# A change to a kernel

A Trainium2 kernel in raw Bass. Each change is traced through the code before it is run; then its result is given, and at the end why.

## The inputs

From the reference program:

~~~python
kernel_name = 'mk_flamingo_gated_d1_seqx_r4_9f9e9b'
~~~

The reference program's inputs, by name, type and shape:

~~~text
x: float32 [4, 1024, 256]
ctx_1024: float32 [4, 154, 256]
g_xattn: float32 [1]
g_ffn: float32 [1]
L0_xattn_Wq: float32 [256, 256]
L0_xattn_bq: float32 [256]
L0_xattn_Wk: float32 [256, 256]
L0_xattn_bk: float32 [256]
L0_xattn_Wv: float32 [256, 256]
L0_xattn_bv: float32 [256]
L0_xattn_Wo: float32 [256, 256]
L0_xattn_bo: float32 [256]
L0_ffn_W1: float32 [256, 1024]
L0_ffn_b1: float32 [1024]
L0_ffn_A1: float32 [3, 256, 8]
L0_ffn_B1: float32 [3, 8, 1024]
L0_ffn_R1: float32 [256, 3]
L0_ffn_W2: float32 [1024, 256]
L0_ffn_b2: float32 [256]
L0_ffn_A2: float32 [3, 1024, 8]
L0_ffn_B2: float32 [3, 8, 256]
L0_ffn_R2: float32 [1024, 3]
~~~

## The kernel

This version passes the check below. Parts that the changes do not touch are left out, as marked.

~~~python
from contextlib import ExitStack
import numpy as np
import concourse.bass as bass
from concourse import mybir
F32 = mybir.dt.float32
F32R = mybir.dt.float32r
ACT = mybir.ActivationFunctionType
ALU = mybir.AluOpType
AX = mybir.AxisListType
B, T, E, S, H = 4, 1024, 256, 154, 16
D = E // H
HID, NE, R = 1024, 3, 8
P = 128
CH = 512
UB = T // CH
TT = CH // P
FT = E // P
HT = HID // P
NG = H // 2
NQ = H // 4
SR = S - P
# ... lines 22 to 24 left out
KS = 96
KA = KS + 2
# ... lines 27 to 31 left out
        self.sem, self.per = sem, per
    def at(self, n, k=None):
        return self.per * n + (self.per if k is None else k)
def build(nc, x, ctx_in, wq, wkv, wo, w1, w2, a1, lora, tables, out):
    with ExitStack() as stack:
        def sb(name, shape, dt=F32):
            return stack.enter_context(nc.sbuf_tensor(name, shape, dt))
        def count(name, per):
            return Count(stack.enter_context(nc.semaphore(name)), per)
        x_ln = sb("x_ln", [P, TT, E])
        x1 = sb("x1", [P, 2, TT, E])
        xn = sb("xn", [P, TT, E])
# ... lines 44 to 49 left out
        heads_t = sb("heads_t", [P, NQ, 16, 32])
# ... lines 51 to 53 left out
        probs = sb("probs", [P, 8, CH])
        probs_r = sb("probs_r", [P, NQ, CH])
# ... lines 56 to 64 stand in the diff
        wq_hi, wq_lo = (sb(f"wq_{n}", [P, FT, E], F32R) for n in ("hi", "lo"))
        wkv_sb = sb("wkv_sb", [P, FT, 2 * E])
        wo_hi, wo_lo = (sb(f"wo_{n}", [P, NQ, E], F32R) for n in ("hi", "lo"))
# ... lines 68 to 70 left out
        lora_sb = sb("lora_sb", [LR, HID + E], F32R)
        km = sb("km", [KA, NG, 2, S], F32R)
        kr = sb("kr", [KA, NG, P], F32R)
# ... lines 74 to 80 stand in the diff
        ln_s = sb("ln_s", [P, 2, TT, 6])
# ... lines 82 to 87 stand in the diff
        gate = sb("gate", [P, 2])
        den = sb("den", [P, NQ, 16])
# ... lines 90 to 106 left out
        sin_k = cols(2 * D).rearrange("p (a d) -> p a d", a=2)
        bq_b, bk_b, bv_b, bo_b = cols(E), cols(E), cols(E), cols(E)
        g_b, mask = cols(2), cols(2)
# ... lines 110 to 115 stand in the diff
        tab_loaded = count("tab_loaded", 16)
        wkv_loaded = count("wkv_loaded", 16)
# ... lines 118 to 120 left out
        const_p = count("const_p", 1)
        const_v = count("const_v", 1)
# ... lines 123 to 131 stand in the diff
        q_ps, q_evac = count("q_ps", 2), count("q_evac", 2)
# ... lines 133 to 138 left out
        pv_ps, pv_t = count("pv_ps", NQ), count("pv_t", NQ)
# ... lines 140 to 145 left out
        w1_ps, w1_hi_s, w1_lo_s = count("w1_ps", HT), count("h_hi_s", HT), count("h_lo_s", HT)
        w2_ps = count("w2_ps", TT)
        g2_c, g2_v, g2_e = count("g2_c", TT), count("g2_v", 16), count("g2_e", 2)
# ... lines 149 to 158 stand in the diff
        flat_h = heads_t[:, :, :, :].rearrange("p a b c -> p (a b c)")
        x1_0, x1_1 = (x1[:, u, :, :].rearrange("p k e -> p (k e)") for u in range(UB))
# ... lines 161 to 206 left out
        def _(pool):
# ... lines 208 to 215 left out
            nc.gpsimd.memset(zs[:, :, :, NL:NL + 1].bitcast(F32), 1.0)
# ... lines 217 to 227 stand in the diff
                    ins = nc.gpsimd.tensor_tensor(x1[:, u, k], x1[:, u, k], bo_b, ALU.add)
# ... lines 229 to 232 left out
            def step(b, u, first=False, last=False):
                c = 2 * b + u
                pool.wait_ge(q_evac.sem, q_evac.at(c))
                nc.gpsimd.tensor_tensor(
                    q_rc.rearrange("p k (h d) -> p k h d", d=D), q_ev.rearrange("p k (h d) -> p k h d", d=D),
                    cos_q[:, u].unsqueeze(2).to_broadcast([P, TT, H, D]), ALU.mult).then_inc(q_cos.sem, 1)
# ... lines 239 to 264 left out
        def _(act):
            def copy(out_ap, in_ap, **kw):
                return nc.scalar.activation(out_ap, in_ap, ACT.Copy, **kw)
            def stage_high(n):
                act.wait_ge(w_loaded[n].sem, 16)
                copy(halves[n][0], staged[n]).then_inc(w_hi[n].sem, 1)
            def norm_hi(c, f2):
                act.wait_ge(o_norm.sem, o_norm.at(c, f2 + 1))
                copy(ns[:, 2 * f2:2 * f2 + 2, :, 0:D].rearrange("p g c d -> p (g c) d"),
                     heads_t[:, 2 * f2:2 * f2 + 2, :, 0:D].rearrange("p g c d -> p (g c) d")).then_inc(o_hi.sem, 1)
# ... lines 275 to 278 left out
            def store(b, u, e):
                act.wait_ge(y_out.sem, y_out.at(e))
                act.dma_start(out_d[b, u], x1[:, u]).then_inc(stored.sem, 16)
# ... lines 282 to 288 stand in the diff
                    act.wait_ge(stored.sem, stored.at(c - 2))
# ... lines 290 to 292 left out
                act.dma_start(x1[:, u], x_d[b, u]).then_inc(x1_loaded[u].sem, 16)
            def load_ctx(b, c):
                act.wait_ge(ln1_out.sem, ln1_out.at(c + 1))
                act.dma_start(ctx_sb[:, 0, :], ctx_in[b, 0:P]).then_inc(ctx_loaded.sem, 16)
                act.dma_start(ctx_sb[0:SR, 1, :], ctx_in[b, P:S]).then_inc(ctx_loaded.sem, 16)
            def xT_high(n, ps, hi_s, banks):
                for f in range(FT):
                    act.wait_ge(ps.sem, ps.at(n, f + 1))
                    copy(xT_hi[:, f, :], banks[:, f, :]).then_inc(hi_s.sem, 1)
# ... lines 302 to 307 stand in the diff
            def gate2_exp(e, pr):
                act.wait_ge(g2_v.sem, g2_v.at(e, 8 * pr + 2))
                nc.scalar.activation(zex[:, 0, 2 * pr:2 * pr + 2], zsh[:, 0, 2 * pr:2 * pr + 2],
                                     ACT.Exp).then_inc(g2_e.sem, 1)
            def gate2_copy(e, pr):
                act.wait_ge(z2T_ps.sem, z2T_ps.at(e, pr + 1))
                copy(zT[:, 256 * pr:256 * pr + 256], psO[0:LR, 0:256]).then_inc(z2T_s.sem, 1)
# ... lines 315 to 317 left out
            def gate1_copy(d):
                act.wait_ge(z1T_ps.sem, z1T_ps.at(d))
                copy(zT[:, :], psO[0:LR, :]).then_inc(z1T_s.sem, 1)
            def step(b, u, first=False, second=False, last=False):
                c = 2 * b + u
                d, e = c - 1, c - 2
# ... lines 324 to 331 stand in the diff
                for lo, done in ((0, q_hi), (64, q_hi2)):
# ... lines 333 to 348 stand in the diff
                if full:
                    gate2_copy(e, 1)
                if not first:
                    gate1_exp(d)
                    gate1_copy(d)
                    for m in range(7):
# ... lines 355 to 363 stand in the diff
                    relu(d, 7)
                reload(b, u, c, full)
                if u == 1 and not last:
# ... lines 367 to 370 left out
                for i, (kind, n) in enumerate(SCORE_STEPS):
                    act.wait_ge(sc_ps.sem, sc_ps.at(c, i + 1))
                    if kind == "rest":
                        dst = probs_r[:, n:n + 2, :]
                    else:
                        dst = probs[:, n % 8:n % 8 + 2, :]
# ... lines 377 to 396 stand in the diff
            with act.Fori(1, B - 1) as b:
                step(b, 0)
                step(b, 1)
            step(B - 1, 0)
# ... lines 401 to 406 stand in the diff
            gate2_copy(d - 1, 1)
# ... lines 408 to 418 left out
        def _(dve):
            V = nc.vector
            def statistics(which, src, c, stat, agg):
                for k in range(TT):
                    V.bn_stats(ln_s[:, which, k, :], src[:, k, :]).then_inc(stat.sem, 1)
                dve.wait_ge(stat.sem, stat.at(c))
# ... lines 425 to 442 stand in the diff
                i = step0
# ... lines 444 to 450 left out
                V.tensor_tensor(zsh[:, s, K], zc[:, s, K, NL:NL + NE],
                                zmax[:, s, K].unsqueeze(2).to_broadcast([P, nk, NE]), ALU.subtract).then_inc(v.sem, 1)
# ... lines 453 to 455 left out
                dve.wait_ge(e.sem, e.at(n, 1 if v is g1_v else k0 // 2 + 1))
# ... lines 457 to 479 left out
            def residual(d, u):
                for j in range(2):
                    dve.wait_ge(wo_ps.sem, wo_ps.at(d, j + 1))
                    if j == 0:
                        dve.wait_ge(xb_ready.sem, xb_ready.at(d))
                    V.scalar_tensor_tensor(out=x1[:, u, 2 * j:2 * j + 2, :],
                                           in0=psX[:, j, :].rearrange("p (k e) -> p k e", k=2),
                                           scalar=gate[:, 0:1], in1=x1[:, u, 2 * j:2 * j + 2, :],
                                           op0=ALU.mult, op1=ALU.add).then_inc(x1_s.sem, 1)
            def xT_low(c, hi_s, lo_s, banks):
                for f in range(FT):
                    dve.wait_ge(hi_s.sem, hi_s.at(c, f + 1))
                    V.tensor_tensor(xT_lo[:, f, :], banks[:, f, :], xT_hi[:, f, :].bitcast(F32),
                                    ALU.subtract).then_inc(lo_s.sem, 1)
            def q_bias(c):
                for j in range(2):
                    dve.wait_ge(q_ps.sem, q_ps.at(c, j + 1))
                    V.tensor_tensor(q_ev[:, 2 * j:2 * j + 2, :], psX[:, j, :].rearrange("p (k e) -> p k e", k=2),
                                    bq_b.unsqueeze(1).to_broadcast([P, 2, E]), ALU.add).then_inc(q_evac.sem, 1)
            def q_sine(c, u):
                dve.wait_ge(q_evac.sem, q_evac.at(c))
                for k in range(TT):
                    V.tensor_tensor(q_rs[:, k, :].rearrange("p (h s d) -> p h s d", s=2, d=D // 2),
                                    q_ev[:, k, :].rearrange("p (h s d) -> p h s d", s=2, d=D // 2)[:, :, ::-1, :],
                                    sin_q[:, u, k, :].rearrange("p (s d) -> p s d", s=2).unsqueeze(1)
                                    .to_broadcast([P, H, 2, D // 2]), ALU.mult).then_inc(q_sin.sem, 1)
            def q_sum(c):
# ... lines 507 to 527 stand in the diff
                    V.tensor_tensor(k_rs[:, a, :].rearrange("p (h s d) -> p h s d", s=2, d=D // 2),
                                    k_ev[:, a, :].rearrange("p (h s d) -> p h s d", s=2, d=D // 2)[:, :, ::-1, :],
                                    sin_k[:, a, :].rearrange("p (s d) -> p s d", s=2).unsqueeze(1)
                                    .to_broadcast([P, H, 2, D // 2]), ALU.mult).then_inc(k_rot.sem, 1)
                dve.wait_ge(k_rot.sem, k_rot.at(b, 3))
                V.tensor_tensor(k_rc, k_rc, k_rs, ALU.add).then_inc(k_rot.sem, 1)
                dve.wait_ge(k_rot.sem, k_rot.at(b, 4))
                kf = k_rc.rearrange("p a (g r) -> p (a g) r", r=32)
                kd = ks[:, :, :, :].rearrange("p a g r -> p (a g) r")
                V.tensor_copy(kd[:, :, 0:64].rearrange("p a (t r) -> p a t r", t=2),
                              kf.unsqueeze(2).to_broadcast([P, 2 * NG, 2, 32])).then_inc(k_split.sem, 1)
                dve.wait_ge(k_split.sem, k_split.at(b, 1))
                V.tensor_tensor(kd[:, :, 64:96], kf, kd[:, :, 0:32].bitcast(F32), ALU.subtract).then_inc(k_split.sem, 1)
# ... lines 541 to 558 stand in the diff
            def h_low(d, m):
                dve.wait_ge(w1_hi_s.sem, w1_hi_s.at(d, m + 1))
                V.scalar_tensor_tensor(out=h_lo[:, m, :], in0=psF[:, (m + 1) % 3, :], scalar=0.0,
                                       in1=h_hi[:, m, :].bitcast(F32), op0=ALU.max,
                                       op1=ALU.subtract).then_inc(w1_lo_s.sem, 1)
# ... lines 564 to 569 left out
            def copy_z2(d, k):
                dve.wait_ge(w2_ps.sem, w2_ps.at(d, k + 1))
                V.tensor_copy(zc[:, 0, k, :], psF[:, F_OF_K[k], E:W2N]).then_inc(g2_c.sem, 1)
            def gates2(d, pr):
                dve.wait_ge(g2_c.sem, g2_c.at(d, 2 * pr + 2))
                gates(0, g2_v, g2_e, d, 2 * pr, 2 * pr + 2, 8 * pr)
            def finish(d, u, k):
                dve.wait_ge(y_ps.sem, y_ps.at(d, k + 1))
                V.scalar_tensor_tensor(out=x1[:, u, k, :], in0=psF[:, F_OF_K[k], 0:E], scalar=gate[:, 1:2],
# ... lines 579 to 585 stand in the diff
                nv = ns[:, G2, :, :].rearrange("p g c r -> p (g c) r")
                dve.wait_ge(pv_t.sem, pv_t.at(c, 2 * f2 + 2))
                V.reciprocal(den[:, G2, :].rearrange("p g c -> p (g c)"), hv[:, :, DSEL]).then_inc(den_inv.sem, 1)
                dve.wait_ge(den_inv.sem, den_inv.at(c, f2 + 1))
                V.tensor_tensor(hv[:, :, 0:D], hv[:, :, 0:D],
                                den[:, G2, :].rearrange("p g c -> p (g c)").unsqueeze(2).to_broadcast([P, 32, D]),
                                ALU.mult).then_inc(o_norm.sem, 1)
            def head_back(c, f2):
# ... lines 594 to 597 left out
                V.tensor_tensor(nv[:, :, D:32], hv[:, :, 0:D], nv[:, :, 0:D].bitcast(F32),
                                ALU.subtract).then_inc(o_lo.sem, 1)
# ... lines 600 to 602 left out
            def gates1(d, meanwhile=None):
                dve.wait_ge(z1_ps.sem, z1_ps.at(d))
                V.tensor_copy(zc[:, 0], psO[:, 0:TT * ZC].rearrange("p (k z) -> p k z", z=ZC)).then_inc(g1_v.sem, 1)
                gates(0, g1_v, g1_e, d, 0, TT, 1, meanwhile)
# ... lines 607 to 617 stand in the diff
                full = not first and not second
# ... lines 619 to 621 left out
                q_bias(c)
# ... lines 623 to 654 stand in the diff
                    for n in ("wo", "a1", "lora1", "lora2"):
# ... lines 656 to 664 left out
                for i in range(0 if first else 1, 16):
                    reduce_max(c, i)
                    if not first:
                        if i in (4, 5):
# ... lines 669 to 693 stand in the diff
            V.memset(kr[:, :, :].bitcast(F32), 0.0).then_inc(const_v.sem, 1)
            V.memset(v_sb[:, :, :], 0.0).then_inc(const_v.sem, 1)
            V.memset(vr_sb[:, :, :], 0.0).then_inc(const_v.sem, 1)
            dve.wait_ge(const_v.sem, 5)
# ... lines 698 to 700 left out
            ins.then_inc(const_v.sem, 1)
            dve.wait_ge(gate_ready.sem, 1)
            V.tensor_scalar(bo_b, bo_b, gate[:, 0:1], None, ALU.mult).then_inc(gbo_ready.sem, 1)
# ... lines 704 to 710 left out
            d, e = LAST, LAST - 1
            head_blocks(d, 3)
# ... lines 713 to 725 stand in the diff
            gates2(e, 1)
# ... lines 727 to 742 left out
        def _(pe):
            mm = nc.tensor.matmul
            ident = ident_r[:, :].bitcast(F32)
            def tokens(k):
                return slice(P * k, P * k + P)
            def transpose_x(c, banks, src_s, ps):
                pe.wait_ge(src_s.sem, src_s.at(c))
                for f in range(FT):
                    for k in range(TT):
                        ins = nc.tensor.transpose(banks[:, f, tokens(k)], xn[:, k, P * f:P * f + P], ident)
# ... lines 753 to 758 stand in the diff
                                              ident[0:SR, 0:SR])
                ins.then_inc(ctxT_ps.sem, 1)
            def project_q(c, first):
                pe.wait_ge(xT_hi_s.sem, xT_hi_s.at(c))
                pe.wait_ge(xT_lo_s.sem, xT_lo_s.at(c))
# ... lines 764 to 774 left out
            def project_out(d, c, second):
# ... lines 776 to 780 left out
                for k in range(TT):
                    o_ps = psX[:, k // 2, E * (k % 2):E * (k % 2) + E]
                    n = 0
                    for w in (wo_hi, wo_lo):
                        for g in range(NQ):
                            ins = mm(o_ps, oT[:, g, tokens(k)], w[:, g, :], start=n == 0, stop=n == 7)
# ... lines 787 to 806 stand in the diff
                if second:
                    for n in ("w1", "w2a", "w2b", "a1", "lora1", "lora2"):
                        pe.wait_ge(w_lo[n].sem, 1)
                    pe.wait_ge(pv_t.sem, pv_t.at(d))
# ... lines 811 to 822 left out
            def hidden_main(d, m, second=False, parts=(0, 1)):
                if parts[0] == 0:
                    if m >= 3:
                        pe.wait_ge(w1_lo_s.sem, w1_lo_s.at(d, m - 2))
# ... lines 827 to 832 left out
            def hidden_lora(d, m):
                if m == 0:
                    pe.wait_ge(z1T_s.sem, z1T_s.at(d))
                mm(psF[:, (m + 1) % 3, :], lora_sb[:, P * m:P * m + P], zT[:, :], start=False, stop=True).then_inc(w1_ps.sem, 1)
# ... lines 837 to 856 stand in the diff
                    pe.wait_ge(qT_v.sem, qT_v.at(c, g // 2 - 1))
# ... lines 858 to 875 left out
            def out_tile(d, k):
                if k == 0:
                    pe.wait_ge(w1_hi_s.sem, w1_hi_s.at(d))
                    pe.wait_ge(w1_lo_s.sem, w1_lo_s.at(d))
# ... lines 880 to 882 left out
                for m in range(HT):
                    for a, w in ((h_hi, w2_hi), (h_lo, w2_hi), (h_hi, w2_lo)):
                        ins = mm(psF[:, F_OF_K[k], 0:W2N], a[:, m, tokens(k)], w[:, m, :], start=n == 0, stop=n == 23)
                        n += 1
# ... lines 887 to 895 stand in the diff
                ins.then_inc(z2T_ps.sem, 1)
            def out_lora(d, pr):
                pe.wait_ge(z2T_s.sem, z2T_s.at(d, pr + 1))
# ... lines 899 to 909 left out
            def scores(c, i):
# ... lines 911 to 915 left out
                for j in range(2):
                    o_ps = psX[:, 2 * (i % 2) + j, :]
                    if kind == "rest":
                        g = 2 * (n + j)
                        mm(o_ps, kr[:, g, :], qT[:, g, :], start=True, stop=False)
                        ins = mm(o_ps, kr[:, g + 1, :], qT[:, g + 1, :], start=False, stop=True)
                    else:
                        ins = mm(o_ps, km[:, n // 2, j, 0:P], qT[:, n // 2, :], start=True, stop=True)
                ins.then_inc(sc_ps.sem, 1)
            def values(c, g, first):
                pe.wait_ge(sc_exp.sem, sc_exp.at(c, PV_AFTER[g]))
                if g == 0:
# ... lines 928 to 959 stand in the diff
                    out_tile(e, 3)
                if first:
                    pe.wait_ge(q_evac.sem, q_evac.at(c))
                else:
# ... lines 964 to 971 stand in the diff
                    lora2_operand(e, 1)
# ... lines 973 to 990 left out
                if not last:
# ... lines 992 to 1002 stand in the diff
            pe.wait_ge(const_v.sem, 1)
            transpose_x(0, psF, ln1_out, xT_ps)
            ctx_transposed(0, ctx_0)
            step(0, 0, first=True)
# ... lines 1007 to 1009 left out
                step(b, 1)
# ... lines 1011 to 1018 stand in the diff
            out_lora(e, 0)
            transpose_x(d, psX[:, 2:4, :], ln2_out, x2T_ps)
# ... lines 1021 to 1037 left out
            lora2_operand(d, 1)
            out_lora(d, 1)
# ... lines 1040 to 1046 stand in the diff
    f = np.float32
    base = (np.arange(0, D, 2, dtype=f) + f(0.4 * D)) / f(1.4 * D)
    inv = (f(1.0) / f(10000.0) ** (np.arange(D // 2, dtype=f) / f(D // 2))).astype(f)
    def cs(pos, down):
        pos = pos.astype(f)
        scale = (base[None, :] ** (pos[:, None] / f(E))).astype(f)
        if down:
            scale = (f(1.0) / scale).astype(f)
# ... lines 1055 to 1064 left out
    mask = np.stack([(head == 0), (head == 1)], 1).astype(f)
    return np.concatenate([cq, sq, ck, sk], 1).astype(f), mask
def kernel(**inputs):
# ... lines 1068 to 1085 left out
    bias = _np.concatenate([i["L0_ffn_b1"], i["L0_ffn_b2"]])
# ... lines 1087 to 1090 left out
    pos, mask = position_tables()
    rows = _np.concatenate([i["L0_xattn_bq"][perm], i["L0_xattn_bk"][perm], i["L0_xattn_bv"], i["L0_xattn_bo"],
# ... lines 1093 to 1104 left out
~~~

## The check

Each version is built for the chip and then run in the instruction-level simulator with its race detector on. The run must end, and the outputs must be finite and agree with the reference within bounds. A version can fail by a data race, a semaphore race, a deadlock, NaN or inf, wrong values, a read of memory that it has not written, or a refusal by the build. The simulator fills memory that was never written with NaN and refuses most reads of bytes that still belong to an earlier tile.

## Change 1, to the kernel above

~~~diff
--- before.py
+++ after.py
@@ -56,9 +56,6 @@
         q_ev = probs[:, 0:2, :].rearrange("p a (k e) -> p (a k) e", e=E)
         q_rc = probs[:, 2:4, :].rearrange("p a (k e) -> p (a k) e", e=E)
         q_rs = probs[:, 4:6, :].rearrange("p a (k e) -> p (a k) e", e=E)
-        k_ev = probs_r[:, 0, :].rearrange("p (a e) -> p a e", a=2)
-        k_rc = probs_r[:, 1, :].rearrange("p (a e) -> p a e", a=2)
-        k_rs = probs_r[:, 2, :].rearrange("p (a e) -> p a e", a=2)
         zT = sb("zT", [LR, CH], F32R)
         h_hi = sb("h_hi", [P, HT, CH], F32R)
         h_lo = sb("h_lo", [P, HT, CH], F32R)
@@ -74,7 +71,7 @@
         v_sb = sb("v_sb", [P, H, 32])
         vr_sb = sb("vr_sb", [P, NQ, P])
         ks = sb("ks", [P, 2, NG, KA], F32R)
-        ctx_sb = x_ln[:, 0:2, :]
+        ctx_sb, k_rc, k_ev, k_rs = x_ln[:, 0:2, :], x_ln[:, 0:2, :], x_ln[:, 2:4, :], xn[:, 0:2, :]
         ctxT = sb("ctxT", [P, FT, S])
         tab = sb("tab", [P, tables.shape[1]])
         ident_r = sb("ident_r", [P, P], F32R)
@@ -82,6 +79,8 @@
         ln_m = sb("ln_m", [P, 2, TT, 2])
         ln_v = sb("ln_v", [P, 2, TT])
         ln_r = sb("ln_r", [P, 2, TT])
+        ln_n = sb("ln_n", [P, 2, TT])
+        ln_b = sb("ln_b", [P, 2, TT])
         half = sb("half", [P, TT])
         eps = sb("eps", [P, TT])
         pace = sb("pace", [P, 1])
@@ -110,6 +109,8 @@
         psX = stack.enter_context(nc.psum_tensor("psX", [P, 4, CH], F32))
         psF = stack.enter_context(nc.psum_tensor("psF", [P, 3, CH], F32))
         psO = stack.enter_context(nc.psum_tensor("psO", [P, CH], F32))
+        def pv_bank(g):
+            return psF[:, g // 2, :] if g % 2 else psO[:, :]
         x_loaded = count("x_loaded", 16)
         x1_loaded = [count(f"x1_loaded{u}", 16) for u in range(2)]
         ctx_loaded = count("ctx_loaded", 32)
@@ -123,9 +124,9 @@
         gate_ready = count("gate_ready", 1)
         gbo_ready = count("gbo_ready", 1)
         ln1_stat, ln1_agg = count("ln1_stat", TT), count("ln1_agg", TT)
-        ln1_eps, ln1_rstd, ln1_out = count("ln1_eps", 1), count("ln1_rstd", 1), count("ln1_out", TT)
+        ln1_eps, ln1_rstd, ln1_out = count("ln1_eps", 1), count("ln1_rstd", 2), count("ln1_out", TT)
         ln2_stat, ln2_agg = count("ln2_stat", TT), count("ln2_agg", TT)
-        ln2_eps, ln2_rstd, ln2_out = count("ln2_eps", 1), count("ln2_rstd", 1), count("ln2_out", TT)
+        ln2_eps, ln2_rstd, ln2_out = count("ln2_eps", 1), count("ln2_rstd", 2), count("ln2_out", TT)
         xb_ready = count("xb_ready", 1)
         xT_ps, xT_hi_s, xT_lo_s = count("xT_ps", FT), count("xT_hi_s", FT), count("xT_lo_s", FT)
         x2T_ps, x2T_hi_s, x2T_lo_s = count("x2T_ps", FT), count("x2T_hi_s", FT), count("x2T_lo_s", FT)
@@ -149,10 +150,10 @@
         z2T_ps, z2T_s = count("z2T_ps", 2), count("z2T_s", 2)
         y_ps, y_out, stored = count("y_ps", TT), count("y_out", TT), count("stored", 16)
         ctxT_ps, ctxT_s = count("ctxT_ps", 1), count("ctxT_s", 1)
-        kv_ps, kv_evac = count("kv_ps", 2), count("kv_evac", 2)
-        v_evac = count("v_evac", 5)
+        k_ps, k_evac = count("k_ps", 1), count("k_evac", 2)
+        v_ps, v_evac = count("v_ps", 1), count("v_evac", 5)
         k_rot, k_split = count("k_rot", 4), count("k_split", 2)
-        km_ps, km_v, km_a = count("km_ps", 3), count("km_v", 6), count("km_a", 2)
+        km_ps, km_v, km_a = count("km_ps", 3), count("km_v", 4), count("km_a", 4)
         x_d = x.rearrange("b (u p k) e -> b u p k e", u=UB, k=TT)
         out_d = out.rearrange("b (u p k) e -> b u p k e", u=UB, k=TT)
         q6, q7 = probs[:, 6, :], probs[:, 7, :]
@@ -217,11 +218,15 @@
             nc.gpsimd.memset(zs[:, :, :, 64 + NL:65 + NL].bitcast(F32), 1.0).then_inc(const_p.sem, 1)
             def rstd(which, agg, eps_s, out_s, c):
                 pool.wait_ge(agg.sem, agg.at(c))
-                nc.gpsimd.tensor_tensor(ln_v[:, which, :], ln_m[:, which, :, 1], eps[:, :],
-                                        ALU.add).then_inc(eps_s.sem, 1)
+                nc.gpsimd.tensor_tensor(ln_v[:, which, :], ln_m[:, which, :, 1], eps[:, :], ALU.add)
+                nc.gpsimd.tensor_scalar(ln_n[:, which, :], ln_m[:, which, :, 0], -1.0, None,
+                                        ALU.mult).then_inc(eps_s.sem, 1)
                 pool.wait_ge(eps_s.sem, eps_s.at(c))
                 nc.gpsimd.tensor_tensor(ln_r[:, which, :], ln_v[:, which, :], half[:, :],
                                         ALU.pow).then_inc(out_s.sem, 1)
+                pool.wait_ge(out_s.sem, out_s.at(c, 1))
+                nc.gpsimd.tensor_tensor(ln_b[:, which, :], ln_n[:, which, :], ln_r[:, which, :],
+                                        ALU.mult).then_inc(out_s.sem, 1)
             def residual_base(b, u):
                 pool.wait_ge(x1_loaded[u].sem, x1_loaded[u].at(b))
                 for k in range(TT):
@@ -282,7 +287,7 @@
             def load(b, u, c):
                 act.wait_ge(ln1_out.sem, ln1_out.at(c - 1))
                 if u:
-                    act.wait_ge(ctxT_ps.sem, ctxT_ps.at(b))
+                    act.wait_ge(k_split.sem, k_split.at(b))
                 act.dma_start(x_ln[:, :, :], x_d[b, u]).then_inc(x_loaded.sem, 16)
             def reload(b, u, c, full):
                 if full:
@@ -302,6 +307,25 @@
             def ctx_copy(b):
                 act.wait_ge(ctxT_ps.sem, ctxT_ps.at(b))
                 copy(ctxT[:, :, :], psF[:, 2, 0:2 * S].rearrange("p (f s) -> p f s", f=FT)).then_inc(ctxT_s.sem, 1)
+            def normalise(which, src, c, rstd, done, free):
+                act.wait_ge(rstd.sem, rstd.at(c))
+                if free is not None:
+                    act.wait_ge(free.sem, free.at(c - 1 if which == 0 else c + 1))
+                for k in range(TT):
+                    nc.scalar.activation(xn[:, k, :], src[:, k, :], ACT.Identity, bias=ln_b[:, which, k:k + 1],
+                                         scale=ln_r[:, which, k:k + 1]).then_inc(done.sem, 1)
+            def key_operands(b):
+                act.wait_ge(km_ps.sem, km_ps.at(b, 2))
+                for hh in range(2):
+                    copy(km[:, 4:8, hh, 0:P], psX[0:KA, 3, :].rearrange("p (g s) -> p g s", g=4),
+                         scale=mask[0:KA, hh:hh + 1]).then_inc(km_a.sem, 1)
+                act.wait_ge(km_ps.sem, km_ps.at(b, 3))
+                rest = psO[0:KA, 0:NG * 32].rearrange("p (g s) -> p g s", g=NG)[:, :, 0:SR]
+                for hh in range(2):
+                    for a in range(2):
+                        ins = copy(kr[:, a::2, 64 * a + 32 * hh:64 * a + 32 * hh + SR], rest[:, a::2, :],
+                                   scale=mask[0:KA, hh:hh + 1])
+                    ins.then_inc(km_a.sem, 1)
             def relu(d, m):
                 act.wait_ge(w1_ps.sem, w1_ps.at(d, m + 1))
                 nc.scalar.activation(h_hi[:, m, :], psF[:, (m + 1) % 3, :], ACT.Relu).then_inc(w1_hi_s.sem, 1)
@@ -324,8 +348,10 @@
                 full = not first and not second
                 if full and not last:
                     load(b + u, 1 - u, c + 1)
-                if full:
-                    gate2_exp(e, 0)
+                if first:
+                    load(0, 1, 1)
+                if u == 0:
+                    key_operands(b)
                 act.wait_ge(q_rot.sem, q_rot.at(c))
                 if not first:
                     act.wait_ge(wo_ps.sem, wo_ps.at(d))
@@ -333,16 +359,15 @@
                     copy(split[:, :].rearrange("p (a r) -> p a r", r=KS)[:, :, lo:lo + 32],
                          q_rc.rearrange("p k (g r) -> p (k g) r", r=32)).then_inc(done.sem, 1)
                 if full:
+                    gate2_exp(e, 0)
+                if not first:
+                    normalise(1, x1[:, 1 - u], d, ln2_rstd, ln2_out, xT_ps)
+                if full:
                     gate2_copy(e, 0)
                 if not first:
                     xT_high(d, x2T_ps, x2T_hi_s, psX[:, 2:4, :])
                 if full:
                     gate2_exp(e, 1)
-                if u == 0:
-                    act.wait_ge(km_ps.sem, km_ps.at(b, 2))
-                    for hh in range(2):
-                        copy(km[:, 4:8, hh, 0:P], psX[0:KA, 1, :].rearrange("p (g s) -> p g s", g=4),
-                             scale=mask[0:KA, hh:hh + 1]).then_inc(km_a.sem, 1)
                 for g in range(0, NG, 2):
                     act.wait_ge(qT_ps.sem, qT_ps.at(c, g + 1))
                     copy(qT[0:KS, g, :], psX[0:KS, g % 4, :]).then_inc(qT_a.sem, 1)
@@ -355,9 +380,12 @@
                         relu(d, m)
                         if full and m == 3:
                             store(b - 1, u, e)
+                        if m == 5 and not last:
+                            normalise(0, x_ln, c + 1, ln1_rstd, ln1_out, x2T_ps)
                 else:
                     for n in ("wo", "a1", "lora1", "lora2", "w2a", "w2b"):
                         stage_high(n)
+                    normalise(0, x_ln, c + 1, ln1_rstd, ln1_out, xT_ps)
                 act.wait_ge(maxT_ps.sem, maxT_ps.at(c))
                 copy(max_f, psO[0:H, :], scale=-1.0).then_inc(maxT_s.sem, 1)
                 if not first:
@@ -377,20 +405,20 @@
                         if n >= 8:
                             act.wait_ge(pv_ps.sem, pv_ps.at(c, n // 4 - 1))
                     nc.scalar.activation(dst, psX[:, 2 * (i % 2):2 * (i % 2) + 2, :], ACT.Exp).then_inc(sc_exp.sem, 1)
-                    if i == 3 and not last:
+                    if i == 1 and not last:
                         xT_high(c + 1, xT_ps, xT_hi_s, psF)
-                    if i == 5 and not last and u == 1:
+                    if i == 3 and not last and u == 1:
                         ctx_copy(b + 1)
                 for f2 in range(2):
                     norm_hi(c, f2)
                     heads_back(c, f2)
             stage_high("wq")
+            normalise(0, x_ln, 0, ln1_rstd, ln1_out, None)
             xT_high(0, xT_ps, xT_hi_s, psF)
             act.wait_ge(tab_loaded.sem, 16)
             nc.scalar.activation(gate[:, :], g_b, ACT.Tanh).then_inc(gate_ready.sem, 1)
+            ctx_copy(0)
             stage_high("w1")
-            load(0, 1, 1)
-            ctx_copy(0)
             step(0, 0, first=True)
             load(1, 0, 2)
             step(0, 1, second=True)
@@ -401,6 +429,7 @@
             step(B - 1, 1, last=True)
             d = 2 * B - 1
             gate2_exp(d - 1, 0)
+            normalise(1, x1[:, 1], d, ln2_rstd, ln2_out, None)
             gate2_copy(d - 1, 0)
             xT_high(d, x2T_ps, x2T_hi_s, psX[:, 2:4, :])
             gate2_exp(d - 1, 1)
@@ -425,18 +454,9 @@
                 V.memset(pace[:, :], 0.0)
                 for k in range(TT):
                     V.bn_aggr(ln_m[:, which, k, :], ln_s[:, which, k, :]).then_inc(agg.sem, 1)
-            def normalise(which, src, c, rstd, done, free):
-                dve.wait_ge(rstd.sem, rstd.at(c))
-                if free is not None:
-                    dve.wait_ge(*free)
-                for k in range(TT):
-                    V.tensor_scalar(xn[:, k, :], src[:, k, :], ln_m[:, which, k, 0:1], ln_r[:, which, k:k + 1],
-                                    ALU.subtract, ALU.mult).then_inc(done.sem, 1)
             def ln1_stats(c):
                 dve.wait_ge(x_loaded.sem, x_loaded.at(c))
                 statistics(0, x_ln, c, ln1_stat, ln1_agg)
-            def ln1_norm(c, free):
-                normalise(0, x_ln, c, ln1_rstd, ln1_out, free)
             def gates(s, v, e, n, k0, k1, step0, meanwhile=None):
                 nk = k1 - k0
                 K = slice(k0, k1)
@@ -507,21 +527,21 @@
                 dve.wait_ge(q_cos.sem, q_cos.at(c))
                 dve.wait_ge(q_sin.sem, q_sin.at(c))
                 V.tensor_tensor(q_rc, q_rc, q_rs, ALU.add).then_inc(q_rot.sem, 1)
-            def keys_and_values(b):
-                dve.wait_ge(kv_ps.sem, kv_ps.at(b, 1))
-                V.tensor_tensor(k_ev[:, 0, :], psX[:, 2, 0:E], bk_b, ALU.add).then_inc(kv_evac.sem, 1)
-                V.tensor_tensor(v_sb[:, :, 0:D], psX[:, 2, E:2 * E].rearrange("p (h d) -> p h d", d=D),
+            def values_bias(b):
+                dve.wait_ge(v_ps.sem, v_ps.at(b))
+                V.tensor_tensor(v_sb[:, :, 0:D], psF[:, 2, 0:E].rearrange("p (h d) -> p h d", d=D),
                                 bv_b.rearrange("p (h d) -> p h d", d=D), ALU.add).then_inc(v_evac.sem, 1)
-                dve.wait_ge(kv_ps.sem, kv_ps.at(b, 2))
-                V.tensor_tensor(k_ev[0:SR, 1, :], psX[0:SR, 3, 0:E], bk_b[0:SR, :], ALU.add).then_inc(kv_evac.sem, 1)
                 for j in range(4):
                     q = slice(32 * j, 32 * j + SR)
                     V.tensor_tensor(vr_sb[q, :, 32 * j:32 * j + D],
-                                    psX[q, 3, E:2 * E].rearrange("p (g j d) -> p g j d", j=4, d=D)[:, :, j, :],
+                                    psF[q, 2, E:2 * E].rearrange("p (g j d) -> p g j d", j=4, d=D)[:, :, j, :],
                                     bv_b[q, :].rearrange("p (g j d) -> p g j d", j=4, d=D)[:, :, j, :],
                                     ALU.add).then_inc(v_evac.sem, 1)
             def rotate_keys(b):
-                dve.wait_ge(kv_evac.sem, kv_evac.at(b))
+                dve.wait_ge(k_ps.sem, k_ps.at(b))
+                V.tensor_tensor(k_ev[:, 0, :], psF[:, 2, 0:E], bk_b, ALU.add).then_inc(k_evac.sem, 1)
+                V.tensor_tensor(k_ev[0:SR, 1, :], psF[0:SR, 2, E:2 * E], bk_b[0:SR, :], ALU.add).then_inc(k_evac.sem, 1)
+                dve.wait_ge(k_evac.sem, k_evac.at(b))
                 V.tensor_tensor(k_rc.rearrange("p a (h d) -> p a h d", d=D), k_ev.rearrange("p a (h d) -> p a h d", d=D),
                                 cos_k.unsqueeze(2).to_broadcast([P, 2, H, D]), ALU.mult).then_inc(k_rot.sem, 1)
                 for a in range(2):
@@ -541,18 +561,12 @@
             def key_operands(b):
                 dve.wait_ge(km_ps.sem, km_ps.at(b, 1))
                 for hh in range(2):
-                    V.tensor_scalar(km[:, 0:4, hh, 0:P], psX[0:KA, 0, :].rearrange("p (g s) -> p g s", g=4),
+                    V.tensor_scalar(km[:, 0:4, hh, 0:P], psX[0:KA, 2, :].rearrange("p (g s) -> p g s", g=4),
                                     mask[0:KA, hh:hh + 1], None, ALU.mult).then_inc(km_v.sem, 1)
-                dve.wait_ge(km_ps.sem, km_ps.at(b, 3))
-                rest = psX[0:KA, 2, 0:NG * 32].rearrange("p (g s) -> p g s", g=NG)[:, :, 0:SR]
+                dve.wait_ge(km_a.sem, km_a.at(b))
+                rest = psO[0:KA, 0:NG * 32].rearrange("p (g s) -> p g s", g=NG)[:, :, 0:SR]
                 for hh in range(2):
                     V.tensor_scalar(km[:, :, hh, P:S], rest, mask[0:KA, hh:hh + 1], None, ALU.mult).then_inc(km_v.sem, 1)
-                for hh in range(2):
-                    for a in range(2):
-                        ins = V.tensor_scalar(
-                            kr[:, a::2, 64 * a + 32 * hh:64 * a + 32 * hh + SR],
-                            rest[:, a::2, :], mask[0:KA, hh:hh + 1], None, ALU.mult)
-                    ins.then_inc(km_v.sem, 1)
             def q_transposed(c, g):
                 dve.wait_ge(qT_ps.sem, qT_ps.at(c, g + 1))
                 V.tensor_copy(qT[0:KS, g, :], psX[0:KS, g % 4, :]).then_inc(qT_v.sem, 1)
@@ -579,7 +593,7 @@
                                        in1=x1[:, u, k, :], op0=ALU.mult, op1=ALU.add).then_inc(y_out.sem, 1)
             def head_blocks(c, g):
                 dve.wait_ge(pv_ps.sem, pv_ps.at(c, g + 1))
-                V.transpose(heads_t[:, g, :, :].rearrange("p c r -> p (c r)"), psO[:, :]).then_inc(pv_t.sem, 1)
+                V.transpose(heads_t[:, g, :, :].rearrange("p c r -> p (c r)"), pv_bank(g)).then_inc(pv_t.sem, 1)
             def head_norm(c, f2):
                 G2 = slice(2 * f2, 2 * f2 + 2)
                 hv = heads_t[:, G2, :, :].rearrange("p g c r -> p (g c) r")
@@ -607,11 +621,6 @@
             def ln2_stats(d, u):
                 dve.wait_ge(x1_s.sem, x1_s.at(d))
                 statistics(1, x1[:, u], d, ln2_stat, ln2_agg)
-            def ln2_norm(d, u):
-                if d is not LAST:
-                    normalise(1, x1[:, u], d, ln2_rstd, ln2_out, (xT_ps.sem, xT_ps.at(d + 1)))
-                else:
-                    normalise(1, x1[:, u], d, ln2_rstd, ln2_out, None)
             def step(b, u, first=False, second=False, last=False):
                 c = 2 * b + u
                 d, e = c - 1, c - 2
@@ -623,32 +632,28 @@
                 if not first:
                     head_back(d, 1)
                 q_sine(c, u)
+                q_sum(c)
+                if first:
+                    rotate_keys(b)
                 if u == 0:
-                    keys_and_values(b)
-                q_sum(c)
+                    values_bias(b)
+                    key_operands(b)
                 if full:
                     copy_z2(e, 0)
+                if not first:
+                    residual(d, 1 - u)
+                    ln2_stats(d, 1 - u)
+                if full:
                     copy_z2(e, 1)
                     gates2(e, 0)
-                if not first:
-                    residual(d, 1 - u)
-                    ln2_stats(d, 1 - u)
-                if full:
                     finish(e, u, 0)
                     finish(e, u, 1)
-                if u == 0:
-                    rotate_keys(b)
-                if not first:
-                    ln2_norm(d, 1 - u)
-                if full:
                     copy_z2(e, 2)
                 if not first:
                     xT_low(d, x2T_hi_s, x2T_lo_s, psX[:, 2:4, :])
                 if full:
                     copy_z2(e, 3)
                     gates2(e, 1)
-                if u == 0:
-                    key_operands(b)
                 for g in range(1, NG, 2):
                     q_transposed(c, g)
                 if first:
@@ -669,25 +674,23 @@
                             h_low(d, i - 4)
                         if i >= 6 and i % 2 == 0:
                             h_low(d, i // 2 - 1)
-                    if i == 9 and not last:
-                        ln1_norm(c + 1, (xT_ps.sem, xT_ps.at(c)) if first else (x2T_ps.sem, x2T_ps.at(d)))
                 if not first:
                     h_low(d, 7)
                 if not last:
                     xT_low(c + 1, xT_hi_s, xT_lo_s, psF)
                 if first:
                     dve.wait_ge(w_lo["w2a"].sem, 1)
-                for g in range(2):
-                    head_blocks(c, g)
+                head_blocks(c, 0)
+                head_blocks(c, 1)
                 head_norm(c, 0)
+                if u == 1 and not last:
+                    rotate_keys(b + 1)
+                head_blocks(c, 2)
                 head_back(c, 0)
-                head_blocks(c, 2)
             dve.wait_ge(const_p.sem, 5)
             V.tensor_copy(ident_r[:, :], ident_0).then_inc(const_v.sem, 1)
             ln1_stats(0)
-            V.memset(probs_r[:, 0:3, :], 0.0).then_inc(const_v.sem, 1)
-            V.memset(ks[:, :, :, KS:KA].bitcast(F32), 1.0)
-            ln1_norm(0, None)
+            V.memset(ks[:, :, :, KS:KA].bitcast(F32), 1.0).then_inc(const_v.sem, 1)
             dve.wait_ge(w_hi["wq"].sem, 1)
             V.tensor_tensor(**low_args("wq")).then_inc(w_lo["wq"].sem, 1)
             xT_low(0, xT_hi_s, xT_lo_s, psF)
@@ -713,13 +716,12 @@
             head_norm(d, 1)
             head_back(d, 1)
             copy_z2(e, 0)
+            residual(d, 1)
+            ln2_stats(d, 1)
             copy_z2(e, 1)
             gates2(e, 0)
-            residual(d, 1)
-            ln2_stats(d, 1)
             finish(e, 0, 0)
             finish(e, 0, 1)
-            ln2_norm(d, 1)
             copy_z2(e, 2)
             xT_low(d, x2T_hi_s, x2T_lo_s, psX[:, 2:4, :])
             copy_z2(e, 3)
@@ -753,6 +755,8 @@
                     ins.then_inc(ps.sem, 1)
             def ctx_transposed(b, src):
                 pe.wait_ge(ctx_loaded.sem, ctx_loaded.at(b))
+                if src is ctx_sb:
+                    pe.wait_ge(w1_lo_s.sem, w1_lo_s.at(2 * b - 2))
                 for f in range(FT):
                     nc.tensor.transpose(psF[:, 2, S * f:S * f + P], src[:, 0, P * f:P * f + P], ident)
                     ins = nc.tensor.transpose(psF[:, 2, S * f + P:S * f + S], src[0:SR, 1, P * f:P * f + P],
@@ -787,20 +791,21 @@
                             n += 1
                     if k % 2:
                         ins.then_inc(wo_ps.sem, 1)
-            def project_kv(b, first):
+            def project_k(b):
                 pe.wait_ge(ctxT_s.sem, ctxT_s.at(b))
-                if first:
-                    pe.wait_ge(wkv_loaded.sem, 16)
+                for o, n, rows in ((0, P, slice(0, P)), (E, SR, slice(P, S))):
+                    for f in range(FT):
+                        ins = mm(psF[0:n, 2, o:o + E], ctxT[:, f, rows], wkv_sb[:, f, 0:E], start=f == 0, stop=f == FT - 1)
+                ins.then_inc(k_ps.sem, 1)
+            def project_v(b):
+                pe.wait_ge(k_evac.sem, k_evac.at(b))
                 for f in range(FT):
-                    ins = mm(psX[:, 2, :], ctxT[:, f, 0:P], wkv_sb[:, f, :], start=f == 0, stop=f == FT - 1)
-                ins.then_inc(kv_ps.sem, 1)
+                    mm(psF[:, 2, 0:E], ctxT[:, f, 0:P], wkv_sb[:, f, E:2 * E], start=f == 0, stop=f == FT - 1)
                 for f in range(FT):
-                    mm(psX[0:SR, 3, :], ctxT[:, f, P:S], wkv_sb[:, f, :], start=f == 0, stop=f == FT - 1)
-                for f in range(FT):
-                    for j in range(1, 4):
-                        ins = mm(psX[32 * j:32 * j + SR, 3, E:2 * E], ctxT[:, f, P:S], wkv_sb[:, f, E:2 * E],
+                    for j in range(4):
+                        ins = mm(psF[32 * j:32 * j + SR, 2, E:2 * E], ctxT[:, f, P:S], wkv_sb[:, f, E:2 * E],
                                  start=f == 0, stop=f == FT - 1)
-                ins.then_inc(kv_ps.sem, 1)
+                ins.then_inc(v_ps.sem, 1)
             def router1(d, second=False):
                 pe.wait_ge(x2T_hi_s.sem, x2T_hi_s.at(d))
                 pe.wait_ge(x2T_lo_s.sem, x2T_lo_s.at(d))
@@ -837,20 +842,17 @@
             def key_transposes(b):
                 pe.wait_ge(k_split.sem, k_split.at(b))
                 for g in range(NG):
-                    ins = nc.tensor.transpose(psX[0:KA, g // 4, tokens(g % 4)].bitcast(F32R), ks[:, 0, g, :], ident_r[:, :])
+                    ins = nc.tensor.transpose(psX[0:KA, 2 + g // 4, tokens(g % 4)].bitcast(F32R), ks[:, 0, g, :], ident_r[:, :])
                     if g % 4 == 3:
                         ins.then_inc(km_ps.sem, 1)
                 for g in range(NG):
-                    ins = nc.tensor.transpose(psX[0:KA, 2, 32 * g:32 * g + SR].bitcast(F32R), ks[0:SR, 1, g, :],
+                    ins = nc.tensor.transpose(psO[0:KA, 32 * g:32 * g + SR].bitcast(F32R), ks[0:SR, 1, g, :],
                                               ident_r[0:SR, 0:SR])
                 ins.then_inc(km_ps.sem, 1)
             def q_transposes(c, g, u, b, first):
                 if g == 0:
                     pe.wait_ge(q_lo.sem, q_lo.at(c))
                     pe.wait_ge(q_hi2.sem, q_hi2.at(c))
-                    if u == 0:
-                        pe.wait_ge(km_v.sem, km_v.at(b))
-                        pe.wait_ge(km_a.sem, km_a.at(b))
                 elif g >= 4 and g % 2 == 0:
                     pe.wait_ge(qT_a.sem, qT_a.at(c, g // 2 - 1))
                 elif g >= 4:
@@ -887,9 +889,7 @@
                 ins.then_inc(w2_ps.sem, 1)
             def lora2_operand(d, pr):
                 pe.wait_ge(g2_v.sem, g2_v.at(d, 8 * pr + 8))
-                if pr == 0:
-                    pe.wait_ge(pv_t.sem, pv_t.at(d + 1) if d is not LAST else pv_t.at(d))
-                else:
+                if pr == 1:
                     pe.wait_ge(z2T_s.sem, z2T_s.at(d, 1))
                 for j in range(2):
                     ins = nc.tensor.transpose(psO[0:LR, tokens(j)].bitcast(F32R), zs[:, 0, 2 * pr + j, :], ident_r[:, :])
@@ -928,32 +928,42 @@
                     pe.wait_ge(maxT_s.sem, maxT_s.at(c))
                     if first:
                         pe.wait_ge(const_v.sem, 6)
-                else:
-                    pe.wait_ge(pv_t.sem, pv_t.at(c, g))
-                mm(psO[:, :], vr_sb[:, g, :], probs_r[:, g, :], start=True, stop=False)
+                if g == 2:
+                    pe.wait_ge(pv_t.sem, pv_t.at(c, 1))
+                mm(pv_bank(g), vr_sb[:, g, :], probs_r[:, g, :], start=True, stop=False)
                 for j in range(4):
                     h = 4 * g + j
-                    ins = mm(psO[32 * j:32 * j + 32, :], v_sb[:, h, :], probs[:, h % 8, :], start=False, stop=True)
+                    ins = mm(pv_bank(g)[32 * j:32 * j + 32, :], v_sb[:, h, :], probs[:, h % 8, :], start=False, stop=True)
                 ins.then_inc(pv_ps.sem, 1)
             def step(b, u, first=False, second=False, last=False):
                 c = 2 * b + u
                 d, e = c - 1, c - 2
                 full = not first and not second
                 project_q(c, first)
+                if first:
+                    project_k(b)
                 if u == 0:
-                    project_kv(b, first)
-                if full:
+                    if not first:
+                        pe.wait_ge(pv_t.sem, pv_t.at(d, 3))
+                    key_transposes(b)
+                    project_v(b)
+                if full:
+                    pe.wait_ge(pv_t.sem, pv_t.at(d, 3))
                     out_tile(e, 0)
                 if not first:
                     project_out(d, c, second)
                 if full:
+                    pe.wait_ge(pv_t.sem, pv_t.at(d))
                     out_tile(e, 1)
+                    if u == 0:
+                        pe.wait_ge(v_evac.sem, v_evac.at(b))
                     out_tile(e, 2)
+                if u == 0:
+                    pe.wait_ge(km_v.sem, km_v.at(b))
+                    pe.wait_ge(km_a.sem, km_a.at(b))
+                if full:
                     lora2_operand(e, 0)
                     out_lora(e, 0)
-                if u == 0:
-                    pe.wait_ge(kv_evac.sem, kv_evac.at(b))
-                    pe.wait_ge(v_evac.sem, v_evac.at(b))
                 if not first:
                     transpose_x(d, psX[:, 2:4, :], ln2_out, x2T_ps)
                 if full:
@@ -964,8 +974,6 @@
                     pe.wait_ge(x1_s.sem, x1_s.at(d))
                     pe.wait_ge(x2T_hi_s.sem, x2T_hi_s.at(d))
                     pe.wait_ge(x2T_lo_s.sem, x2T_lo_s.at(d))
-                if u == 0:
-                    key_transposes(b)
                 for g in range(NG):
                     q_transposes(c, g, u, b, first)
                 if full:
@@ -992,11 +1000,12 @@
                     if not first:
                         pe.wait_ge(w1_lo_s.sem, w1_lo_s.at(d, 7))
                     transpose_x(c + 1, psF, ln1_out, xT_ps)
-                    if u == 1:
-                        pe.wait_ge(w1_lo_s.sem, w1_lo_s.at(d))
-                        ctx_transposed(b + 1, ctx_sb)
                 for i in range(10):
                     scores(c, i)
+                    if i == 1 and u == 1 and not last:
+                        ctx_transposed(b + 1, ctx_sb)
+                    if i == 6 and u == 1 and not last:
+                        project_k(b + 1)
                     if i in PV_SLOT:
                         values(c, PV_SLOT[i], first)
                 values(c, 3, first)
@@ -1011,8 +1020,10 @@
             step(B - 1, 0)
             step(B - 1, 1, last=True)
             d, e = LAST, LAST - 1
+            pe.wait_ge(pv_t.sem, pv_t.at(d, 3))
             out_tile(e, 0)
             project_out(d, None, False)
+            pe.wait_ge(pv_t.sem, pv_t.at(d))
             out_tile(e, 1)
             out_tile(e, 2)
             lora2_operand(e, 0)
@@ -1040,7 +1051,7 @@
 SCORE_STEPS = [("rest", 0), ("main", 0), ("main", 2), ("main", 4), ("main", 6),
                ("rest", 2), ("main", 8), ("main", 10), ("main", 12), ("main", 14)]
 PV_AFTER = [3, 5, 8, 10]
-PV_SLOT = {4: 0, 6: 1, 9: 2}
+PV_SLOT = {3: 0, 5: 1, 8: 2}
 LAST = B * UB - 1
 F_OF_K = [0, 1, 2, 0]
 def position_tables():
~~~

### Trace

1. Hunks in order.
- `k_ev/k_rc/k_rs` move from `probs_r` to `x_ln[:,2:4]`, `x_ln[:,0:2]` (shared with `ctx_sb`) and `xn[:,0:2]`.
- `ln_n` and `ln_b` are added. `pv_bank(g)` gives psO for even g, psF banks 0 and 1 for g = 1 and 3.
- `ln*_rstd` goes to 2 per pass. `k_ps`, `k_evac` and `v_ps` replace `kv_*`; `km_v` and `km_a` become 4 each.
- Pool `rstd` gains two instructions. `load` waits `k_split` instead of `ctxT_ps`.
- ACT gains `normalise` and `key_operands`; DVE loses its `normalise`. The orders of ACT, DVE and PE steps change.
- `project_kv` splits into `project_k` and `project_v`, both in psF bank 2. Key transposes go to psX 2, 3 and psO. Waits on `pv_t`, `v_evac`, `km_*` move. `PV_SLOT` becomes 3, 5, 8.

2. Are the moved key buffers written before being read? `k_ev[0:SR,1,:]` covers 26 rows, yet the multiply reads 128. The others are `x_ln[26:,3,:]`, filled by the load of x (pass 0 for batch 0) before `ln1_stats`, so they are finite. `k_rc` and `k_rs` are written whole. The removed `probs_r` memset served the old alias, and its increment moves to the `ks` memset: ident 1, ks 2, kr 3, v_sb 4, vr_sb 5, matching `wait_ge(const_v.sem, 5)`.

3. Can `x_ln` be overwritten while the keys use it? `load(0,1,1)` waits `k_split.at(0)` = 2, incremented by the last two key instructions. `k_ps` follows `ctxT_ps`, which follows `transpose_x(0)` on PE, and matmuls complete in program order, so overwriting `ctx_sb` and `xn` is ordered too. For batch b+1, `load_ctx` waits `ln1_out.at(c+1)`, and the next `load(b,1,..)` waits `k_split.at(b)`. Closed.

4. Pool `rstd`: `ln_n` carries the `eps_s` increment; `ln_r` gives `out_s` 1, which is waited for, and `ln_b` gives 2. ACT waits `rstd.at(c)` = 2c+2. SBUF operands are legal on Pool, and an ACTIVATE takes per-partition scale and bias. The value is x·r − m·r, the right one.

5. PSUM for the keys. `project_k` runs the group in columns 0:E to its end, then starts rows 0:SR in E:2E. The Trainium skill's PSUM page says `first_mm` clears bits and not data, so the finished group survives. `project_v` starts one group in each quadrant for columns E:2E. DVE reads psX 2, ACT reads psX 3 and then psO, and DVE reads psO only after `km_a.at(b)`. No bank is shared at one time.

6. The removed `project_kv` held `if first: pe.wait_ge(wkv_loaded.sem, 16)`. `project_k` reads `wkv_sb` with only `ctxT_s` as its wait. No printed line waits on `wkv_loaded` now. The body of `project_q` and the load code are left out, so an order may exist there; this stays a probable race.

7. New use of psF bank 0 by `values(c,1)`. It waits `sc_exp.at(c, 5)` only; `if g == 2` has the `pv_t` wait. DVE `xT_low(c+1, ..., psF)` reads psF bank 0 after `h_low(d,7)`. ACT's own read is covered, since `xT_high` follows exp 1 and `sc_exp` 5 is later. DVE's read is covered only by `pv_t.at(c,1)`, which PE meets at slot 8, after slot 5 has written bank 0. The waits at the head of `scores` are left out. On the printed lines this read and write look unordered too.

8. ACT's `normalise` waits. The code is `free.at(c - 1 if which == 0 else c + 1)`, with `c` the function's own parameter.
- For `which == 1` the call passes d: `xT_ps.at(d+1)`, the same as the removed `(xT_ps.sem, xT_ps.at(d + 1))`.
- In the first step the call passes c+1 = 1: `xT_ps.at(0)` = 2, already met. The same as the removed `xT_ps.at(c)`.
- In other steps the call is `normalise(0, x_ln, c + 1, ln1_rstd, ln1_out, x2T_ps)`, giving `x2T_ps.at(c)`. The removed code used `x2T_ps.at(d)` with d = c−1.

9. Is the extra pass harmless? `at(n)` is `per*n + per`, with per FT = 2. `transpose_x(d, psX[:, 2:4, :], ln2_out, x2T_ps)` increments twice a step, starting with d = 0 in step(0,1). ACT's `xT_high(d, x2T_ps, ...)` waits up to 2d+2, confirming that numbering. In step(0,1), c = 1 and d = 0:
- x2T_ps reaches 2 after the transposes of d = 0.
- At m == 5, ACT waits for `x2T_ps.at(1)` = 4.
- Counts 3 and 4 come from `transpose_x(1, ...)`, in step(1,0) on PE.

10. Can PE reach step(1,0) with ACT held there? ACT still owes `relu(d, 6)`, `relu(d, 7)`, `ln1_out` of pass 2, `maxT_s` and every `sc_exp` of pass 1. PE, before leaving step(0,1), runs `transpose_x(c + 1, psF, ln1_out, xT_ps)`, which waits `ln1_out.at(2)`, and `values(c, g)`, which waits `sc_exp`. The former comes only from the ACT `normalise` that is blocked. So PE waits on ACT and ACT on PE, with no other incrementer of `x2T_ps` printed or plausible. For a middle trip c = 4: available 2·3+2 = 8, wanted 10, the same failure, though it is never reached.

11. Could the first step already hang? ACT runs `normalise`, `xT_high`, `ctx_copy(0)`, then `load(0,1,1)` on `k_split`. DVE reaches `rotate_keys(0)` after `q_sum`, PE having issued `project_k(0)` straight after `project_q`. `project_v` waits `k_evac`, which DVE gives before it needs `v_ps`. `key_operands` closes with 4 and 4. The first step completes, so the block falls in step(0,1).

12. Remaining moves. `ctx_transposed(b+1)` waits `w1_lo_s.at(2b)` = at(d), met by then. `project_k(b+1)` at i == 6 waits on `ctx_copy` at i == 3. DVE `rotate_keys(b+1)` precedes `head_blocks(c,2)`, while slot 8 needs only `pv_t.at(c,1)`. `out_tile(e,2)` waits `v_evac`. No cycle there.

13. Weighing. The wait for `x2T_ps` one pass too far blocks on every schedule and rests entirely on printed lines. The races of steps 6 and 7 would come earlier in time, but each depends on lines left out. The forecast is a deadlock in the second step, a data race being the main rival.

Verdict before the run: it deadlocks (chance of passing: 2 in 100).

### Result

The version failed with a data race.

~~~text
RaceCondition: Single-core race (core 0)
READ(wkv_sb) without proper synchronization with prior op WRITE(wkv_sb) that updates wkv_loaded to 16, but this READ only waited on wkv_loaded >= 0. The prior op is SDMA packets on HWDGE queue of SP (qSPDynamicHW) engines 0,1,2,3,4,5,6,7,8,9,10,11,12,13,14,15 (#6 on engine 0).
Prior Instruction I-58 :  SP DMACopy out=[dt.float32@wkv_sb_set:[[1024, 128], [512, 2], [1, 512]]] in=[dt.float32@in_wkv_dram_set:[[512, 128], [65536, 2], [1, 512]]] queue=qSPDynamicHW mode=Copy oob_is_err=True cce_op=AluOpType.bypass single_packet=False ant_dge_precooked=True  update:S[wkv_loaded]+=16
Current Instruction I-2834 :  PE Matmult wait:S[ctxT_s]>=1 out=[dt.float32@psF_set+1024:[[1536, 128], [1, 256]]] in=[dt.float32@wkv_sb_set:[[1024, 128], [1, 256]], dt.float32@ctxT_set:[[308, 128], [1, 128]]] start_tensor_calc=True stop_tensor_calc=False tile_size=(128, 128) tile_position=(0, 0) 
~~~

## Trying a fix

Step 6 found this fault: PE reads `wkv_sb` in `project_k` with `wkv_loaded >= 0`, against SP's +16. Restore the dropped wait before the first `project_k`. The same slip, a misplaced or missing wait, stands in steps 7 and 9; both are mended too.

~~~diff
--- before.py
+++ after.py
@@ -311,5 +311,5 @@
                 act.wait_ge(rstd.sem, rstd.at(c))
                 if free is not None:
-                    act.wait_ge(free.sem, free.at(c - 1 if which == 0 else c + 1))
+                    act.wait_ge(free.sem, free.at(c + 1 if which == 1 else c - 1 if free is xT_ps else c - 2))
                 for k in range(TT):
                     nc.scalar.activation(xn[:, k, :], src[:, k, :], ACT.Identity, bias=ln_b[:, which, k:k + 1],
@@ -942,4 +942,5 @@
                 project_q(c, first)
                 if first:
+                    pe.wait_ge(wkv_loaded.sem, 16)
                     project_k(b)
                 if u == 0:
@@ -1007,4 +1008,6 @@
                     if i == 6 and u == 1 and not last:
                         project_k(b + 1)
+                    if i == 5 and not last:
+                        pe.wait_ge(xT_lo_s.sem, xT_lo_s.at(c + 1))
                     if i in PV_SLOT:
                         values(c, PV_SLOT[i], first)
~~~

The load wait orders every later PE read of `wkv_sb`. ACT's `x2T_ps` count now names pass d, already transposed, so step(0,1) can go on. The `xT_lo_s` wait at slot 5 protects psF bank 0; DVE's `xT_low` needs only ACT's reads at exp step 1, so it adds no cycle. The last pass skips it. The remaining risk is a wait dropped beside a left-out line, or an order in the new key path that these faults hid. Chance of passing: 77 in 100.

The patched version passed the check.

The run confirms the three waits together; the hunks for `x2T_ps` and `xT_lo_s` were not tested alone, and the patched version was not run on a chip. The patch cures the race. For bank 0 alone it adds more order than needed: `xT_lo_s.at(c + 1)` also waits for f = 1, which reads bank 1. "DVE's `xT_low` needs only ACT's reads" is false: DVE must first finish `h_low(d, 7)`, except in the first step.

## Why change 1 failed

The Trainium skill's page on DMA says that only the full increment of 16 tells that all data has landed. Before the change, the wait in `project_kv` protected the weights. The value projections come after the first `project_k(b)` on PE's queue, and so do the later key projections, so one wait is enough.

A chip has no such order either: if the load were late, the first key projection would use stale weights. How often that would happen was not run.

The trace in hindsight. Step 6 found the real pair and quoted the lost line, but called it only "a probable race" because the body of `project_q` and the load code were out of view. The printed diff was enough to rank it higher: the old code had that same `project_q` before it and still carried its own wait, and the change deletes the wait while keeping the read.

Step 13 then ranked a hang in the second step above it. `project_k(0)` runs in the first step, as step 11 itself traced, so the race is met before the hang; step 13 admitted that order and set it aside.

The arithmetic of steps 8 to 10 holds on the printed lines, and the patched version passes with `c - 2`, which gives pass d. That hang was never run, since the race stopped the run first.

Step 7 holds on the printed lines too, though no message names its pair. Only the write by `values(c, 1)` lacked order there: `values(c, 3)` comes after the `pv_t.at(c, 1)` wait of g = 2, and DVE gives that count after `xT_low`.

Step 12 says too much with "met by then": `transpose_x` is preceded by a wait for `w1_lo_s.at(d, 7)` only, so no printed line makes `h_low(d, 7)` finished at slot 1. The wait in `ctx_transposed` is what orders it, and it closes no cycle on the printed lines, because `h_low(d, 7)` waits for `relu(d, 7)`, which ACT runs before its score steps.

To carry over. When a change splits or replaces a helper, list each wait in the removed body and find where it stands before the first remaining read of the same buffer. A load wait that is gone while its read stays is a fault at that first read (here a race) unless something else orders the two, and it is met before any hang in a later step.
